# A change to a kernel

A Trainium2 kernel in raw Bass. Each change is traced through the code before it is run; then its result is given, and at the end why.

## The inputs

From the reference program:

~~~python
kernel_name = 'mk_gnn_preln_d1_gnn_r8_cac31f'
_drawn_inputs = setup_inputs
def setup_inputs(seed: int=0):
    np.random.seed(seed)
    _w = jnp.asarray
    def _rec_inputs():
        import jax
        import jax.numpy as jnp
        _gk = jax.random.key(seed)
        x = -0.0003713 + 1 * jax.random.normal(jax.random.fold_in(_gk, 1), (6250, 128), jnp.float32)
        _s = jax.random.randint(jax.random.fold_in(_gk, 2), (50000,), 0, 6250, jnp.int32)
        _d = jax.random.randint(jax.random.fold_in(_gk, 3), (50000,), 0, 6250, jnp.int32)
        _loop = jnp.arange(6250, dtype=jnp.int32)
        src = jnp.concatenate([_s, _d, _loop])
        dst = jnp.concatenate([_d, _s, _loop])
        _o = jnp.argsort(dst, stable=True)
        src = src[_o]
        dst = dst[_o]
        edge_type_8 = jax.random.randint(jax.random.fold_in(_gk, 12), (106250,), 0, 8, jnp.int32)
        return (x, src, dst, edge_type_8)
    x, src, dst, edge_type_8 = _rec_inputs()
    def _L0_gnn_setup():
        import jax, jax.numpy as jnp
        import numpy as np
        N_NODES = 12500
        N_EDGES = 75000
        DIM = 128
        NUM_RELS = 8
        key = jax.random.key(seed)
        k_x, k_ei, k_et, k_w, k_root = jax.random.split(key, 5)
        x = jax.random.normal(k_x, (N_NODES, DIM), dtype=jnp.float32)
        edge_index = jax.random.randint(k_ei, (2, N_EDGES), 0, N_NODES, dtype=jnp.int64)
        edge_type = jax.random.randint(k_et, (N_EDGES,), 0, NUM_RELS, dtype=jnp.int64)
        W = jax.random.normal(k_w, (NUM_RELS, DIM, DIM), dtype=jnp.float32) * 0.05
        W_root = jax.random.normal(k_root, (DIM, DIM), dtype=jnp.float32) * 0.05
        bias = jnp.zeros((DIM,), dtype=jnp.float32)
        return {'x': x, 'W': W, 'W_root': W_root, 'bias': bias, 'edge_index': edge_index, 'edge_type': edge_type}
    _L0_gnn_all = _L0_gnn_setup()
    _L0_gnn_in = {k: v for k, v in _L0_gnn_all.items() if k in ('W', 'W_root', 'bias')}
    del _L0_gnn_all
    return {'x': x, 'src': src, 'dst': dst, 'edge_type_8': edge_type_8, 'L0_gnn_W': _L0_gnn_in['W'], 'L0_gnn_W_root': _L0_gnn_in['W_root'], 'L0_gnn_bias': _L0_gnn_in['bias']}
def setup_inputs(seed=0):
    import zlib
    import numpy as np
    out = dict(_drawn_inputs(seed))
    spreads = {'L0_gnn_bias': (0.0, 0.1)}
    factors = {}
    for name, (base, spread) in spreads.items():
        noise = np.random.default_rng([zlib.crc32(name.encode()), seed]).standard_normal(out[name].shape)
        drawn = base * np.exp(spread * noise) if base else spread * noise
        out[name] = jnp.asarray(drawn.astype(out[name].dtype))
    for name, factor in factors.items():
        out[name] = (out[name] * factor).astype(out[name].dtype)
    return out
~~~

## The kernel

This version passes the check below. Parts that the changes do not touch are left out, as marked.

~~~python
from contextlib import ExitStack
from math import ceil, floor, sqrt
import numpy as np
import concourse.bass as bass
from concourse import mybir
P = 128
F = 128
R = 8
N = 6250
E = 106250
WHOLE = 48
SPARE = 5
RAW = P + SPARE
TILES = WHOLE + ceil((E - WHOLE * P) / RAW)
GT = 3
GROUPS = 5
IT = GT * GROUPS
BLK = 116
ITERS = ceil(TILES / IT)
BLOCKS = ceil(N / BLK)
LAG = 2
GALL = ceil(TILES / GT)
ENDG = (ITERS - 1) * GROUPS
LASTB = range(BLOCKS - LAG - 1, BLOCKS)
ENDB = LASTB[0] - 1
ENDI = ITERS - 2
EARLY = ENDI * GROUPS
LASTN = N - (BLOCKS - 1) * BLK
LC = N // P
REST = N - P * LC
REST_CUTS = (0, REST // 16 * 16, REST)
NORM_CUTS = [0, 4] + list(range(10, 47, 6)) + [LC + 1]
# ... lines 33 to 36 left out
RING = 5
LIVE = 4
SEG = BLK * R
RC = 126
RG = RC // GT
CHUNKS = ceil(TILES / RC)
ROWS_L = TILES - (CHUNKS - 1) * RC
PAD_DST = N
PAD_TYPE = 31
# ... lines 46 to 51 stand in the diff
    a, b = j * NODES_PER_TILE, (j + 1) * NODES_PER_TILE
    spread = lambda nodes: FLAT * sqrt(nodes * N / E)
    return max(0, floor(a - spread(a))), ceil(b + 1 + spread(b))
EDGES_L = E - start_of(TILES - 1)
WINDOWS = [window(j) for j in range(GT)]
WINN = WINDOWS[-1][1]
WIN = WINN * R
OHW = max(b - a for a, b in WINDOWS) * R
SPAN = RING * BLK
TRASH = ceil(BLOCKS * SEG / P) * P
INV_STEPS = 3
ADDS = R + 1
# ... lines 64 to 70 stand in the diff
NODE_BITS = 13
NOWHERE = 1023
HOLE = float(NOWHERE << NODE_BITS)
LOOPS = 16
SLOTS = 32
# ... lines 76 to 81 stand in the diff
assert WINN == 32 and BLOCKS == ITERS and GALL * GT == TILES and GALL == ENDG + 2 and CH * LOADS == BLOCKS
assert XG * GT > IT and XG <= 2 * GROUPS and N < 1 << NODE_BITS and WHOLE >= XG * GT and RC % GT == 0 and ROWS_L % GT == 0
def rgcn(nc, x, src, dst, etype, w, w_root, bias, out):
    f32, bf16, i32 = mybir.dt.float32, mybir.dt.bfloat16, mybir.dt.int32
    ALU, ACT, AX = mybir.AluOpType, mybir.ActivationFunctionType, mybir.AxisListType
    table = nc.dram_tensor("h_table", [N, F], f32, kind="Internal").ap()
    sums = nc.dram_tensor("segment_sums", [TRASH + P, VW], f32, kind="Internal").ap()
    with ExitStack() as ctx:
        def sb(name, shape, dt=f32):
            return ctx.enter_context(nc.sbuf_tensor(name, shape, dt))
# ... lines 92 to 119 left out
        ends = sb("ends", [RC, 2, RAW])
# ... lines 121 to 128 left out
        words_i = sb("words_i", [P, 2 * RC], i32)
        key_i = sb("key_i", [P, 2 * RC], i32)
        src_i = sb("src_i", [P, CHUNKS * RC], i32)
        key_f = sb("key_f", [P, CHUNKS * RC])
        loop_key = sb("loop_key", [GT * SLOTS, CHUNKS * RG])
# ... lines 134 to 140 stand in the diff
        loophot = sb("loophot", [GT * SLOTS, GROUPS, WIN], bf16)
        ring = sb("ring", [P, 2, R, SPAN + WINN])
        blk = sb("blk", [P, R, BLK])
# ... lines 144 to 165 left out
        dev = sb("dev", [P, GALL])
# ... lines 167 to 169 left out
        row_bad = sb("row_bad", [RC, 4, CHUNKS])
        row_ok = sb("row_ok", [RC, CHUNKS])
        row_gap = sb("row_gap", [RC, 4, CHUNKS])
        ext = sb("ext", [P, CHECKS])
        bad = sb("bad", [P, CHECKS])
# ... lines 175 to 214 left out
        src0_f, dst_conv, type_conv, src_conv = sem("src0_f"), sem("dst_conv"), sem("type_conv"), sem("src_conv")
        src0_T, heads_ready, base_T, laps_T = sem("src0_T"), sem("heads_ready"), sem("base_T"), sem("laps_T")
        src0_i, base_ready, minus_base_ready = sem("src0_i"), sem("base_ready"), sem("minus_base_ready")
        laps_ready, at_ready, near_step = sem("laps_ready"), sem("at_ready"), sem("near_step")
        off_step, prep_step = sem("off_step"), sem("prep_step")
        word_low = sem("word_low")
        words_full, words_T, words_sb, key_i_ready, src_ready, key_ready = (
            sem("words_full"), sem("words_T"), sem("words_sb"), sem("key_i_ready"), sem("src_ready"), sem("key_ready"))
        top_full, loops_T, loop_key_ready = sem("top_full"), sem("loops_T"), sem("loop_key_ready")
        idx_ready, onehot_ready, loophot_ready = sem("idx_ready"), sem("onehot_ready"), sem("loophot_ready")
        gathered = [sem(f"gathered{j}") for j in range(2 * IT)]
        group_summed, group_added = sem("group_summed"), sem("group_added")
# ... lines 227 to 233 left out
        check_step, bad_ready, bad_sum, flag_ready = sem("check_step"), sem("bad_ready"), sem("bad_sum"), sem("flag_ready")
# ... lines 235 to 243 left out
        def static(i, value=0):
            return isinstance(i, int) and i == value
        def tiles_in(i, q):
            return GT if not isinstance(i, int) else max(0, min(GT, TILES - i * IT - q * GT))
        def block_of(i, lag):
            return i - lag if not isinstance(i, int) or 0 <= i - lag < BLOCKS else None
        def slot_at(i):
            return IT if isinstance(i, int) and i in (1, 3) else 0
        def uses_of(i):
            return (i // 2 + 1) if isinstance(i, int) and i < AHEAD - 1 else i - 1
# ... lines 254 to 262 stand in the diff
            eng.sem_inc(passed, 1)
        def run_iterations(eng, iteration, end, before_loop=lambda: None):
            for i in range(0, STATICS):
                iteration(i)
            before_loop()
            with eng.Fori(STATICS, ENDI) as i:
                iteration(i)
            end()
# ... lines 271 to 274 left out
        lapsT = fin_flat[0:1, 0:GALL]
# ... lines 276 to 281 left out
        def _(sp):
# ... lines 283 to 285 left out
            def chunks(a, v):
                w, done = RAW + (a == 1), edges_in[a]
# ... lines 288 to 296 left out
            def load_x(k):
                at = slice(NORM_CUTS[k], min(NORM_CUTS[k + 1], LC))
# ... lines 299 to 313 left out
            for k in range(NORM_STEPS):
                at = slice(NORM_CUTS[k], min(NORM_CUTS[k + 1], LC))
# ... lines 316 to 444 left out
        def _(act):
# ... lines 446 to 448 left out
            def deviations(k):
                at = slice(NORM_CUTS[k], NORM_CUTS[k + 1])
                act.wait_ge(aggr_done, k + 1)
                nc.scalar.activation(std[:, at], mv[:, at, 1], ACT.Sqrt, bias=eps[:, :]).then_inc(std_ready, 1)
            def tile_deviations(q):
                at = slice(q * GT, (q + 1) * GT)
# ... lines 455 to 481 left out
            def words_to_sbuf(part):
                c0, n = PARTS[part]
                act.wait_ge(words_T, part + 1)
                if part:
                    act.wait_ge(src_ready, part)
                nc.scalar.activation(words_i[:, 0:n * RC], wordsT[:, 0:n * RC], ACT.Identity,
                                     bias=hole[:, :]).then_inc(words_sb, 1)
            def keys_to_float(part):
                c0, n = PARTS[part]
                act.wait_ge(key_i_ready, part + 1)
                nc.scalar.activation(key_f[:, c0 * RC:(c0 + n) * RC], key_i[:, 0:n * RC], ACT.Copy).then_inc(key_ready, 1)
            words_to_sbuf(0)
            keys_to_float(0)
            def tile_h(q):
                act.wait_ge(t_norm_ready, q + 1)
                for t in range(q * GT, (q + 1) * GT):
                    nc.scalar.activation(hg[:, t, :], hg[:, t, :], ACT.Relu, bias=t_nmr[:, t:t + 1],
# ... lines 499 to 504 stand in the diff
            def own(b):
                if static(b):
                    act.wait_ge(h_blocks_in, 16 * (LOADS * (len(BLK_CUTS) - 1) + 1))
# ... lines 508 to 543 left out
            def iteration(i):
                b = block_of(i, LAG)
                slot = slot_of(b) if b is not None else None
                for q in range(GROUPS):
# ... lines 548 to 561 left out
                    if b is not None:
# ... lines 563 to 566 left out
                        if q == 3:
                            own_to_sbuf(b)
                        if q == 4:
# ... lines 570 to 579 stand in the diff
                own(ENDB)
                stage(EARLY, 0, GROUPS)
                take_counts(ENDB, slot_of(ENDB))
                stage(EARLY + 1, 1, GROUPS)
                own_to_sbuf(ENDB)
# ... lines 585 to 590 left out
            def all_sources():
                act.wait_ge(src_ready, len(PARTS))
# ... lines 593 to 595 left out
            with act.If(general):
                def block_h(b, n):
# ... lines 598 to 606 left out
                    for r in range(R):
                        at = (r % (R // 2)) * BLK
# ... lines 609 to 614 left out
        def _(dve):
# ... lines 616 to 626 left out
            def moments(k):
                dve.wait_ge(x_in[k], 16 * (len(REST_CUTS) if k == NORM_STEPS - 1 else 1))
                for c in range(NORM_CUTS[k], NORM_CUTS[k + 1]):
                    last = nc.vector.bn_stats(stats[:, c, :], x_all[:, c, :])
# ... lines 631 to 634 left out
                for c in range(NORM_CUTS[k], NORM_CUTS[k + 1]):
                    last = nc.vector.bn_aggr(mv[:, c, :], stats[:, c, :])
                last.then_inc(aggr_done, 1)
            def scales(k):
                at = slice(NORM_CUTS[k], NORM_CUTS[k + 1])
# ... lines 640 to 644 left out
            def tile_moments(q):
                for t in range(q * GT, (q + 1) * GT):
                    dve.wait_ge(gathered[t], 16)
                    last = nc.vector.bn_stats(t_stats[:, t, :], hg[:, t, :])
                last.then_inc(t_stats_done, 1)
                dve.wait_ge(t_stats_done, q + 1)
                for t in range(q * GT, (q + 1) * GT):
                    last = nc.vector.bn_aggr(t_mv[:, t, :], t_stats[:, t, :])
                last.then_inc(t_aggr_done, 1)
            def tile_scales(q):
                at = slice(q * GT, (q + 1) * GT)
# ... lines 656 to 661 left out
            def group_heads():
                dve.wait_ge(dst_conv, 1)
                dve.wait_ge(ident_made, 2)
                nc.vector.tensor_tensor(heads[:, :, :], heads_of[:, :, 0].unsqueeze(1).to_broadcast([RC, CHUNKS, RG]),
                                        dst_of[:, :, 0].unsqueeze(2).to_broadcast([RC, CHUNKS, RG]),
                                        ALU.mult).then_inc(heads_ready, 1)
                nc.vector.tensor_copy(lead[:, :, :], heads_of[:, :, 0].unsqueeze(2)
                                      .to_broadcast([RC, RG, GT])).then_inc(heads_ready, 1)
            def first_ranks():
                dve.wait_ge(rows_made, 1)
                nc.vector.tensor_scalar(off1[:, :], row_at[:, :], WHOLE - 0.5, 1000.0, ALU.is_lt, ALU.mult).then_inc(off_step, 1)
                nc.vector.tensor_scalar(off2[:, :], row_at[:, :], TILES - 1.5, 1000.0, ALU.is_gt, ALU.mult).then_inc(off_step, 1)
                dve.wait_ge(off_step, 2)
                nc.vector.scalar_tensor_tensor(out=off[:, :], in0=off1[:, :], scalar=1.0, in1=off2[:, :],
                                               op0=ALU.add, op1=ALU.add).then_inc(off_step, 1)
# ... lines 677 to 679 left out
            def group_bases():
                dve.wait_ge(base_T, 2)
                nc.vector.tensor_scalar(minus_base[:, :], leadT, -1.0, None, ALU.mult).then_inc(minus_base_ready, 1)
                nc.vector.tensor_copy(base[:, :], baseT).then_inc(base_ready, 1)
# ... lines 684 to 687 left out
            def prep_done():
                dve.wait_ge(prep_step, steps[0])
            def run_ends(part):
# ... lines 691 to 696 stand in the diff
                if part == 0:
                    counted(nc.vector.memset(ends[0:WHOLE, 0, P:RAW], 0.0))
                    prep_done()
            def ranks_and_words(part):
                c0, n = PARTS[part]
                if part == 0:
                    dve.wait_ge(src_conv, 1)
                counted(nc.vector.scalar_tensor_tensor(out=loop_val[:, 0:n, :], in0=near_key[:, 0:n, :], scalar=ABOVE,
                                                       in1=ends[:, 0:n, :], op0=ALU.subtract, op1=ALU.mult))
                for k in range(n):
                    counted(nc.vector.scalar_tensor_tensor(
                        out=rank[:, k, :], in0=dst_of[:, c0 + k, 0:RAW], scalar=rank_from[:, c0 + k:c0 + k + 1],
                        in1=ends[:, k, :], op0=ALU.subtract, op1=ALU.mult))
                counted(nc.vector.scalar_tensor_tensor(out=words[:, 0:n, :], in0=near_key[:, 0:n, :],
                                                       scalar=float(1 << NODE_BITS), in1=e_rows[:, 0, c0:c0 + n, 0:RAW],
                                                       op0=ALU.mult, op1=ALU.add))
                prep_done()
                counted(nc.vector.scalar_tensor_tensor(out=words[:, 0:n, :], in0=ends[:, 0:n, :], scalar=1.0,
                                                       in1=words[:, 0:n, :], op0=ALU.add, op1=ALU.mult))
                prep_done()
            def spare_into_hole(part, k):
                c0, n = PARTS[part]
                counted(nc.vector.scalar_tensor_tensor(
                    out=fill[:, k % 2, 0:n, :], in0=rank[:, 0:n, 0:P], scalar=-(k + 1.0),
                    in1=words[:, 0:n, P + k:P + k + 1].to_broadcast([RC, n, P]), op0=ALU.is_equal, op1=ALU.mult))
                prep_done()
                last = nc.vector.tensor_tensor(words[:, 0:n, 0:P], words[:, 0:n, 0:P], fill[:, k % 2, 0:n, :], ALU.add)
                if k == SPARE - 1:
                    last.then_inc(words_full, 1)
                else:
                    counted(last)
                    prep_done()
            def loop_tops(part):
                c0, n = PARTS[part]
                for k in range(n):
                    counted(nc.vector.max(out=top[:, c0 + k, 0:8], in_=loop_val[:, k, :]))
                prep_done()
                for k in range(n):
                    counted(nc.vector.match_replace(out=loop_rest[:, k, :], in_to_replace=top[:, c0 + k, 0:8],
                                                    in_values=loop_val[:, k, :], imm_value=0.0))
                prep_done()
                for k in range(n):
                    last = nc.vector.max(out=top[:, c0 + k, 8:LOOPS], in_=loop_rest[:, k, :])
                last.then_inc(top_full, 1)
            def split_words(part):
                c0, n = PARTS[part]
                dve.wait_ge(words_sb, part + 1)
                if part:
                    dve.wait_ge(key_ready, part)
                nc.vector.tensor_scalar(key_i[:, 0:n * RC], words_i[:, 0:n * RC], NODE_BITS, None,
                                        ALU.arith_shift_right).then_inc(key_i_ready, 1)
                skip = WHOLE if part == 0 else 0
                dve.wait_ge(key_i_ready, part + 1)
                nc.vector.tensor_scalar(words_i[:, skip:n * RC], words_i[:, skip:n * RC],
                                        (1 << NODE_BITS) - 1, None, ALU.bitwise_and).then_inc(word_low, 1)
                dve.wait_ge(word_low, part + 1)
                nc.vector.tensor_scalar(src_i[:, c0 * RC + skip:(c0 + n) * RC], words_i[:, skip:n * RC],
                                        N - 1, None, ALU.min).then_inc(src_ready, 1)
            def loop_keys(part):
                c0, n = PARTS[part]
                dve.wait_ge(loops_T, part + 1)
                nc.vector.tensor_scalar(loop_key[:, c0 * RG:(c0 + n) * RG], loopsT[:, 0:n * RG],
                                        -1.0, ABOVE, ALU.mult, ALU.add).then_inc(loop_key_ready, 1)
            check_steps = [0]
            def checked(instruction):
                check_steps[0] += 1
                return instruction.then_inc(check_step, 1)
            def checks_done():
                dve.wait_ge(check_step, check_steps[0])
            def loops_differ(part):
                c0, n = PARTS[part]
                checked(nc.vector.scalar_tensor_tensor(out=unequal[:, 0:n, :], in0=e_rows[:, 0, c0:c0 + n, 0:RAW], scalar=HOLE,
                                                       in1=dst_of[:, c0:c0 + n, 0:RAW], op0=ALU.add, op1=ALU.subtract))
                checks_done()
                checked(nc.vector.tensor_tensor(unequal[:, 0:n, :], unequal[:, 0:n, :], ends[:, 0:n, :], ALU.mult))
                checks_done()
# ... lines 773 to 779 stand in the diff
                if 1 <= k < ZERO_STEPS:
                    clear_ring(k)
                if k == 5:
# ... lines 783 to 789 left out
            nc.vector.memset(ext[:, :], 0.0).then_inc(check_step, 1)
# ... lines 791 to 802 left out
            dve.wait_ge(key_ready, 1)
            dve.wait_ge(loop_key_ready, 1)
            def windows_in_ring():
                dve.wait_ge(low_made, 1)
                dve.wait_ge(base_ready, 1)
                nc.vector.tensor_tensor(dev[:, :], base[:, 0:GALL], low[:, 0:GALL], ALU.subtract).then_inc(near_step, 1)
# ... lines 809 to 812 left out
                nc.vector.tensor_scalar(near[:, EARLY:], near[:, EARLY:], float(BLK), None, ALU.max).then_inc(near_step, 1)
                dve.wait_ge(near_step, 3)
                nc.vector.tensor_tensor(near[:, :], near[:, :], low[:, 0:GALL], ALU.add).then_inc(near_step, 1)
                dve.wait_ge(laps_made, 1)
                dve.wait_ge(near_step, 4)
# ... lines 818 to 832 stand in the diff
                    nc.vector.tensor_scalar(onehot[:, t, 0:(e - a) * R].rearrange("p (r n) -> p r n", r=R), by_node[:, :, a:e],
                                            key_f[:, bass.ds(i * IT + t, 1)], None,
                                            ALU.is_equal).then_inc(onehot_ready, 1)
                    if between:
# ... lines 837 to 845 stand in the diff
                    dve.wait_ge(group_added, g)
                dve.wait_ge(group_summed, g + 1)
                nc.vector.tensor_tensor(ring[:, :, :, at], ring[:, :, :, at],
                                        acc[:, q, :, :].rearrange("p a (r n) -> p a r n", r=R),
                                        ALU.add).then_inc(group_added, 1)
            def finish_sums(b, groups):
                dve.wait_ge(group_added, groups)
                def fold():
                    k = b // RING
                    nc.vector.tensor_tensor(ring[:, :, :, 0:WINN], ring[:, :, :, 0:WINN], ring[:, :, :, SPAN:],
                                            ALU.add).then_inc(fold_done, 1)
# ... lines 857 to 859 left out
                    nc.vector.memset(ring[:, :, :, SPAN:], 0.0).then_inc(fold_done, 1)
# ... lines 861 to 868 left out
            def make_block(b):
                slot = bass.ds((b % RING) * BLK, BLK)
                dve.wait_ge(own_T, b + 1)
                for half, z_done in ((0, z_low), (1, z_high)):
# ... lines 873 to 877 left out
                    nc.vector.scalar_tensor_tensor(out=own_part, in0=ring[:, 1, rs, slot], scalar=LOOP_FLAG / 2,
                                                   in1=ownT.unsqueeze(1).to_broadcast([P, R // 2, BLK]),
                                                   op0=ALU.is_ge, op1=ALU.mult).then_inc(own_part_made, 1)
# ... lines 881 to 883 left out
                    nc.vector.tensor_tensor(blk[:, rs, :], ring[:, 0, rs, slot], own_part, ALU.add).then_inc(blk_made, 1)
            def inverse_counts(b):
                def without_flag():
                    dve.wait_ge(cnt_sb, b + 1)
                    nc.vector.tensor_scalar(unflag[:, :], cnt[:, :], LOOP_FLAG / 2, 1.0 - LOOP_FLAG, ALU.is_ge,
                                            ALU.mult).then_inc(inv_step, 1)
                def at_least_one():
                    dve.wait_ge(inv_step, INV_STEPS * b + 1)
                    nc.vector.scalar_tensor_tensor(out=cnt1[:, :], in0=cnt[:, :], scalar=1.0, in1=unflag[:, :],
                                                   op0=ALU.max, op1=ALU.add).then_inc(inv_step, 1)
                def inverse():
# ... lines 895 to 901 stand in the diff
                x_b = x_all[0:BLK, bass.ds(b, 1), :].rearrange("p a f -> p (a f)")
                def term(k):
                    def step():
                        done = y_ready if k == ADDS - 1 else term_added
                        if k == 0:
# ... lines 907 to 909 left out
                            nc.vector.tensor_tensor(x_b, zp[0:BLK, 0:F], x_b, ALU.add).then_inc(done, 1)
# ... lines 911 to 918 left out
                        at = (r % (R // 2)) * F
                        nc.vector.scalar_tensor_tensor(out=x_b, in0=fin[0:BLK, r // (R // 2), at:at + F],
                                                       scalar=inv[:, r:r + 1], in1=x_b,
                                                       op0=ALU.mult, op1=ALU.add).then_inc(done, 1)
                    return step
# ... lines 924 to 929 stand in the diff
                    if done is not None:
                        if q == 1:
                            between = inverse_counts(done)
                        if q >= 2:
                            between = add_terms(done, range((q - 2) * 3, (q - 1) * 3))
# ... lines 935 to 940 left out
                    if isinstance(g, int) and g + 1 < XG:
                        tile_scales(g + 1)
                    if static(i):
                        if q == 0:
# ... lines 945 to 987 stand in the diff
                checked(nc.vector.tensor_tensor(row_gap[:, 2, :], dst_of[:, :, RAW], dst_of[:, :, 0], ALU.subtract))
# ... lines 989 to 994 stand in the diff
                for j in (0, 2):
                    for to, side in ((from_node, 0), (to_node, 1)):
                        checked(nc.vector.scalar_tensor_tensor(out=to[:, :], in0=in_group[:, j:j + 1],
# ... lines 998 to 1003 stand in the diff
                checked(nc.vector.tensor_scalar(row_bad[:, 3, :], row_gap[:, 3, :], SPARE + 0.5, None, ALU.is_lt))
                checks_done()
# ... lines 1006 to 1025 stand in the diff
                for step in steps:
                    step()
            def add_last_terms(b):
                x_b = x_all[0:BLK, b, :]
                dve.wait_ge(z_root, b + 1)
                nc.vector.tensor_tensor(x_b, zp[0:BLK, 0:F], x_b, ALU.add).then_inc(term_added, 1)
                dve.wait_ge(z_low, b + 1)
                dve.wait_ge(inv_step, INV_STEPS * (b + 1))
                for r in range(R):
# ... lines 1035 to 1037 left out
                    if r == 0:
                        dve.wait_ge(y_ready, b)
                        nc.vector.tensor_scalar(even[:, :], z, inv[:, r:r + 1], None, ALU.mult).then_inc(term_added, 1)
                    else:
                        to = x_b if r % 2 else even[:, :]
                        dve.wait_ge(term_added, terms_before(b) + r)
                        nc.vector.scalar_tensor_tensor(out=to, in0=z, scalar=inv[:, r:r + 1], in1=to,
                                                       op0=ALU.mult, op1=ALU.add).then_inc(term_added, 1)
                dve.wait_ge(term_added, terms_before(b + 1))
# ... lines 1047 to 1087 stand in the diff
                def chained(ins, k):
                    ins.then_inc(g_step, 1)
                    dve.wait_ge(g_step, k)
                    settled(dve)
# ... lines 1092 to 1130 left out
                def block_means(b, n, first_step):
# ... lines 1132 to 1136 left out
                    for r in range(R):
                        last = nc.vector.tensor_scalar(g_s[0:n, r, 0:F], g_s[0:n, r, 0:F], g_c[0:n, r:r + 1], None, ALU.mult)
# ... lines 1139 to 1147 left out
        def _(pe):
# ... lines 1149 to 1157 left out
            def word_transposes(part):
                c0, n = PARTS[part]
                pe.wait_ge(words_full, part + 1)
                for k in range(n):
                    last = nc.tensor.transpose(wordsT[:, k * RC:(k + 1) * RC], words[:, k, 0:P], ident[0:RC, 0:RC])
                last.then_inc(words_T, 1)
            def loop_transposes(part):
                c0, n = PARTS[part]
                pe.wait_ge(top_full, part + 1)
                pe.wait_ge(words_sb, part + 1)
                for k in range(n):
                    for j in range(GT):
                        last = nc.tensor.matmul(loopsT[j * SLOTS:(j + 1) * SLOTS, k * RG:(k + 1) * RG],
                                                top[:, c0 + k, :], heads_of[:, :, j], start=True, stop=True,
                                                tile_position=(0, j * SLOTS))
                last.then_inc(loops_T, 1)
# ... lines 1174 to 1210 left out
            def count_transposes(b):
# ... lines 1212 to 1214 left out
                for r in range(R):
                    last = nc.tensor.transpose(cntT[:, r:r + 1], cnt_row[:, r, :], ident[0:1, 0:1])
                last.then_inc(cnt_T, 1)
            def relations(b, r0, r1, done):
# ... lines 1219 to 1222 left out
                for r in range(r0, r1):
                    at = (r % (R // 2)) * F
                    last = nc.tensor.matmul(fin[0:BLK, r // (R // 2), at:at + F], blk[:, r, :], w_sb[:, r, :],
                                            start=True, stop=True)
                if done is not None:
                    last.then_inc(done, 1)
# ... lines 1229 to 1232 left out
                pe.wait_ge(cnt_sb, b + 1)
                root(BLK, True).then_inc(z_root, 1)
            def iteration(i):
# ... lines 1236 to 1245 stand in the diff
                        count_laps()
                    if static(i, 2) and q == 0:
                        pe.wait_ge(at_ready, 1)
# ... lines 1249 to 1254 left out
                    if b is not None:
                        if q == 2:
                            own_transpose(b)
                        if q == 3:
# ... lines 1259 to 1270 stand in the diff
                b1, b2, b3 = LASTB
                sums_of(ENDI, 0, GT)
                relations(ENDB - 1, R // 2 - 1, R // 2, z_low)
                root_of(ENDB - 1)
# ... lines 1275 to 1289 left out
                pe.wait_ge(group_added, EARLY + 3)
# ... lines 1291 to 1307 left out
            with pe.If(general):
# ... lines 1309 to 1314 left out
                def block_out(b, n):
# ... lines 1316 to 1318 left out
                    for r in range(R):
                        at = (r % (R // 2)) * BLK
                        last = nc.tensor.transpose(fin[:, r // (R // 2), at:at + n], g_s[0:n, r, 0:F], ident[0:n, 0:n])
# ... lines 1322 to 1331 left out
def kernel(**inputs):
# ... lines 1333 to 1336 left out
    for name in _INS:
        a = np.ascontiguousarray(inputs[name])
        arrays[f"in_{name}"] = a
        args.append(nc.dram_tensor(f"in_{name}", a.shape, mybir.dt.from_np(a.dtype), kind="ExternalInput").ap())
# ... lines 1341 to 1344 left out
~~~

## The check

Each version is built for the chip and then run in the instruction-level simulator with its race detector on. The run must end, and the outputs must be finite and agree with the reference within bounds. A version can fail by a data race, a semaphore race, a deadlock, NaN or inf, wrong values, a read of memory that it has not written, or a refusal by the build. The simulator fills memory that was never written with NaN and refuses most reads of bytes that still belong to an earlier tile.

## Change 1, to the kernel above

~~~diff
--- before.py
+++ after.py
@@ -46,6 +46,7 @@
 EPS = 1e-5
 NODES_PER_TILE = N * RAW / E
 FLAT = 6.0
+PLACES = 8
 def start_of(t):
     return t * P if t <= WHOLE else WHOLE * P + (t - WHOLE) * RAW
 def window(j):
@@ -64,7 +65,6 @@
 VW = F + 4
 XG = 8
 AHEAD = LAG + 3
-STATICS = LAG + 5
 ZERO_CUTS = [0, 3200, 4800, 6400, 8000, 2 * R * (SPAN + WINN)]
 ZERO_STEPS = len(ZERO_CUTS) - 1
 H_STORES = 16 * (NORM_STEPS + len(REST_CUTS) - 1)
@@ -76,6 +76,10 @@
 ABOVE = 4096.0
 LOOP_FLAG = 1024.0
 PARTS = ((0, 1), (1, 2), (3, 2), (5, 2))
+PART_GROUPS = [c0 * RG for c0, n in PARTS]
+PART_FROM = 3
+PART_ITERS = 4
+STATICS = PART_FROM + PART_ITERS * (len(PARTS) - 1) + 2
 CHECKS = 4 * len(PARTS) + 5
 RAW_TILES = ceil(E / P)
 RAW_LAST = E - (RAW_TILES - 1) * P
@@ -134,7 +138,7 @@
         base = sb("base", [P, CHUNKS * RG])
         near = sb("near", [P, GALL])
         laps = sb("laps", [P, GALL])
-        at_i = sb("at_i", [1, GALL], i32)
+        at_i = sb("at_i", [1, ITERS, PLACES], i32)
         idx = sb("idx", [P, IT], i32)
         hg = sb("hg", [P, 2 * IT, F])
         onehot = sb("onehot", [P, IT, OHW])
@@ -254,9 +258,10 @@
         def from_x(i, q):
             return isinstance(i, int) and i * GROUPS + q < XG
         def part_at(i, q, step_i, step_q):
-            if not isinstance(i, int) or q != step_q or not (i - step_i) % 2 or not 1 <= i - step_i <= 2 * len(PARTS) - 3:
+            if not isinstance(i, int) or q != step_q:
                 return None
-            return (i - step_i + 1) // 2
+            part, rest = divmod(i - PART_FROM - step_i, PART_ITERS)
+            return part + 1 if rest == 0 and 0 <= part < len(PARTS) - 1 else None
         def terms_before(b):
             return (ADDS - 1) * b + (max(0, b - ENDB) if isinstance(b, int) else 0)
         def settled(eng):
@@ -499,6 +504,8 @@
                                          scale=t_rstd[:, t:t + 1]).then_inc(t_h_ready, 1)
             def stage(g, q, ahead):
                 act.wait_ge(group_summed, g + 1)
+                if isinstance(g, int) and g + ahead in PART_GROUPS:
+                    act.wait_ge(src_ready, PART_GROUPS.index(g + ahead) + 1)
                 settled(act)
                 nc.scalar.activation(idx[:, q * GT:(q + 1) * GT], src_i[:, bass.ds((g + ahead) * GT, GT)],
                                      ACT.Copy).then_inc(idx_ready, 1)
@@ -570,10 +577,10 @@
                             counts_to_sbuf(b)
                             clear(b, slot, 1)
                             clear(b, slot, 0)
-                    if part_at(i, q, 1, 2) is not None:
-                        words_to_sbuf(part_at(i, q, 1, 2))
-                    if part_at(i, q, 1, 4) is not None:
-                        keys_to_float(part_at(i, q, 1, 4))
+                    if part_at(i, q, 3, 2) is not None:
+                        words_to_sbuf(part_at(i, q, 3, 2))
+                    if part_at(i, q, 3, 4) is not None:
+                        keys_to_float(part_at(i, q, 3, 4))
             def end():
                 b1, b2, b3 = LASTB
                 stage(EARLY - 1, GROUPS - 1, GROUPS)
@@ -691,6 +698,8 @@
                 c0, n = PARTS[part]
                 d = dst_of[:, c0:c0 + n, :]
                 dve.wait_ge(type_conv, c0 + n)
+                if part:
+                    checks_done()
                 counted(nc.vector.tensor_tensor(ends[:, 0:n, :], d[:, :, 0:RAW], d[:, :, 1:RAW + 1], ALU.subtract))
                 counted(nc.vector.tensor_tensor(near_key[:, 0:n, :], d[:, :, 0:RAW], e_rows[:, 2, c0:c0 + n, 0:RAW], ALU.add))
                 prep_done()
@@ -773,7 +782,7 @@
             def extremes(part):
                 c0, n = PARTS[part]
                 for k, (v, op) in enumerate(((ends, ALU.max), (ends, ALU.min), (unequal, ALU.max), (unequal, ALU.min))):
-                    checked(nc.vector.tensor_reduce(ext[0:RC, 4 * part + k:4 * part + k + 1], v[:, 0:n, :], AX.XY, op))
+                    checked(nc.vector.tensor_reduce(ext[0:RC, k * len(PARTS) + part:k * len(PARTS) + part + 1], v[:, 0:n, :], AX.XY, op))
             nc.vector.memset(top[:, :, :], 0.0).then_inc(top_made, 1)
             for k in range(NORM_STEPS):
                 moments(k)
@@ -818,15 +827,25 @@
                 nc.vector.tensor_scalar(laps[:, :], near[:, :], laps_at[:, 0:1], None, ALU.is_ge).then_inc(laps_ready, 1)
             def places():
                 dve.wait_ge(laps_T, 1)
-                nc.vector.scalar_tensor_tensor(out=at_i[:, :], in0=lapsT, scalar=-float(SPAN), in1=near[0:1, :],
-                                               op0=ALU.mult, op1=ALU.add).then_inc(at_ready, 1)
+                for p0, p1 in ((2, GROUPS), (GROUPS, (ITERS - 1) * GROUPS), ((ITERS - 1) * GROUPS, GALL + 2)):
+                    rows, cols = slice(p0 // GROUPS, (p1 - 1) // GROUPS + 1), slice(p0 % GROUPS, (p1 - 1) % GROUPS + 1)
+                    span = lambda v: v.rearrange("p (i q) -> p i q", q=cols.stop - cols.start)
+                    last = nc.vector.scalar_tensor_tensor(out=at_i[:, rows, cols], in0=span(lapsT[:, p0 - 2:p1 - 2]),
+                                                          scalar=-float(SPAN), in1=span(near[0:1, p0 - 2:p1 - 2]),
+                                                          op0=ALU.mult, op1=ALU.add)
+                last.then_inc(at_ready, 1)
                 dve.wait_ge(at_ready, 1)
                 dve.wait_ge(ring_cleared, ZERO_STEPS)
             by_node = iota[:, :].rearrange("p (r n) -> p r n", r=R)
+            def places_of(i, q0=0, q1=GROUPS):
+                at = [dve.alloc_register(f"at{i if isinstance(i, int) else 'loop'}_{q}") for q in range(q0, q1)]
+                dve.load(at, at_i[0:1, bass.ds(i, 1), q0:q1].rearrange("p a q -> p (a q)"))
+                return q0 * [None] + [dve.snap(reg, donate=True, min_val=0, max_val=SPAN - 1) for reg in at]
             def onehots(i, q, n, between):
                 g = i * GROUPS + q
-                if not static(i):
-                    dve.wait_ge(group_summed, g - GROUPS + 1)
+                if isinstance(g, int) and g in PART_GROUPS:
+                    dve.wait_ge(key_ready, PART_GROUPS.index(g) + 1)
+                    dve.wait_ge(loop_key_ready, PART_GROUPS.index(g) + 1)
                 for j in range(n):
                     t = q * GT + j
                     a, e = WINDOWS[j]
@@ -837,9 +856,8 @@
                         between.pop(0)()
                 nc.vector.tensor_scalar(loophot[:, q, :], iota[0:GT * SLOTS, :], loop_key[:, bass.ds(g, 1)], None,
                                         ALU.is_equal).then_inc(loophot_ready, 1)
-            def add_group(g, q, n, cleared_slots):
-                start = dve.value_load(at_i[0:1, bass.ds(g, 1)], min_val=0, max_val=SPAN - 1)
-                at = bass.ds(start, WINN)
+            def add_group(g, q, place, cleared_slots=None):
+                at = bass.ds(place, WINN)
                 if cleared_slots is not None:
                     dve.wait_ge(slot_clear, cleared_slots)
                 if not static(g):
@@ -895,7 +913,6 @@
                     if not static(b):
                         dve.wait_ge(y_ready, b)
                     dve.wait_ge(inv_step, INV_STEPS * b + 2)
-                    settled(dve)
                     nc.vector.reciprocal(inv[:, :], cnt1[:, :]).then_inc(inv_step, 1)
                 return [without_flag, at_least_one, inverse]
             def add_terms(b, terms):
@@ -924,6 +941,7 @@
                 return [term(k) for k in terms]
             def iteration(i):
                 b, done = block_of(i, LAG), block_of(i, LAG + 1)
+                at = None if static(i) else places_of(i)
                 for q in range(GROUPS):
                     g = i * GROUPS + q
                     between = []
@@ -945,43 +963,53 @@
                             windows_in_ring()
                         if q == 1:
                             places()
-                    if not (isinstance(g, int) and (g < 2 or g - 2 >= GALL)):
-                        at = (i - 1, q + 3) if q < 2 else (i, q - 2)
-                        add_group(g - 2, at[1], tiles_in(*at), 2 * (done + 1) if q == 2 and done is not None else None)
+                            at = places_of(i, 2)
+                    if not isinstance(g, int) or g >= 2:
+                        add_group(g - 2, (q - 2) % GROUPS, at[q], 2 * (done + 1) if q == 2 and done is not None else None)
                     if q == 1 and b is not None:
                         finish_sums(b, min(i * GROUPS, GALL) if isinstance(i, int) else i * GROUPS)
                     if q == 3 and b is not None:
                         make_block(b)
                     if part_at(i, q, 0, 0) is not None:
                         run_ends(part_at(i, q, 0, 0))
-                    if part_at(i, q, 0, 1) is not None:
-                        ranks_and_words(part_at(i, q, 0, 1))
                     if part_at(i, q, 0, 2) is not None:
                         loops_differ(part_at(i, q, 0, 2))
-                    if part_at(i, q, 0, 3) is not None:
-                        spare_into_hole(part_at(i, q, 0, 3), 0)
-                        spare_into_hole(part_at(i, q, 0, 3), 1)
                     if part_at(i, q, 0, 4) is not None:
-                        spare_into_hole(part_at(i, q, 0, 4), 2)
-                        spare_into_hole(part_at(i, q, 0, 4), 3)
+                        extremes(part_at(i, q, 0, 4))
                     if part_at(i, q, 1, 0) is not None:
-                        spare_into_hole(part_at(i, q, 1, 0), 4)
-                    if part_at(i, q, 1, 1) is not None:
-                        loop_tops(part_at(i, q, 1, 1))
+                        ranks_and_words(part_at(i, q, 1, 0))
                     if part_at(i, q, 1, 2) is not None:
-                        extremes(part_at(i, q, 1, 2))
-                    if part_at(i, q, 1, 3) is not None:
-                        split_words(part_at(i, q, 1, 3))
-                    if part_at(i, q, 1, 4) is not None:
-                        loop_keys(part_at(i, q, 1, 4))
-                    if static(i, 0) and q == 3:
+                        spare_into_hole(part_at(i, q, 1, 2), 0)
+                    if part_at(i, q, 2, 0) is not None:
+                        spare_into_hole(part_at(i, q, 2, 0), 1)
+                    if part_at(i, q, 2, 2) is not None:
+                        spare_into_hole(part_at(i, q, 2, 2), 2)
+                    if part_at(i, q, 2, 4) is not None:
+                        loop_tops(part_at(i, q, 2, 4))
+                    if part_at(i, q, 3, 0) is not None:
+                        spare_into_hole(part_at(i, q, 3, 0), 3)
+                        spare_into_hole(part_at(i, q, 3, 0), 4)
+                    if part_at(i, q, 3, 3) is not None:
+                        split_words(part_at(i, q, 3, 3))
+                    if part_at(i, q, 3, 4) is not None:
+                        loop_keys(part_at(i, q, 3, 4))
+                    if static(i, 2) and q == 0:
                         loops_differ(0)
-                    if static(i, 0) and q == 4:
+                    if static(i, 2) and q == 4:
                         extremes(0)
-            def check_order():
-                cols, c1 = [], 4 * len(PARTS)
-                for part in range(len(PARTS)):
-                    cols += [(0.5, ALU.is_gt), (-1.5, ALU.is_lt), (0.5, ALU.is_gt), (-0.5, ALU.is_lt)]
+                    if static(i, STATICS - 2) and q == 1:
+                        row_gaps()
+                    if static(i, STATICS - 2) and q == 2:
+                        row_limits()
+                    if static(i, STATICS - 1):
+                        if q == 0:
+                            rows_in_order()
+                        if q == 1:
+                            places_in_order()
+                        if q == 2:
+                            whole_order()
+            C1 = 4 * len(PARTS)
+            def row_gaps():
                 checked(nc.vector.tensor_reduce(in_group[:, :], heads_of.rearrange("p g j -> p j g"), AX.X, ALU.add))
                 for k, (at, than) in enumerate(((0, minus_base), (RAW - 1, minus_base))):
                     checked(nc.vector.tensor_tensor(row_gap[:, k, :], dst_of[:, :, at], than[:, :], ALU.add))
@@ -989,6 +1017,7 @@
                 checked(nc.vector.tensor_tensor(row_gap[:, 3, :], dst_of[:, :, P], rank_from[:, :], ALU.subtract))
                 checked(nc.vector.tensor_scalar(row_ok[:, :], row_at[:, :], TILES - 0.5, None, ALU.is_lt))
                 checks_done()
+            def row_limits():
                 for to, side in ((from_node, 0), (to_node, 1)):
                     checked(nc.vector.tensor_scalar(to[:, :], in_group[:, 1:2], float(WINDOWS[1][side]), None, ALU.mult))
                 checks_done()
@@ -998,6 +1027,7 @@
                                                                scalar=float(WINDOWS[j][side]), in1=to[:, :],
                                                                op0=ALU.mult, op1=ALU.add))
                     checks_done()
+            def rows_in_order():
                 checked(nc.vector.tensor_scalar(row_bad[:, 0, :], row_gap[:, 0, :], from_node[:, 0:1], None, ALU.is_lt))
                 checked(nc.vector.tensor_scalar(row_bad[:, 1, :], row_gap[:, 1, :], to_node[:, 0:1], None, ALU.is_ge))
                 checked(nc.vector.tensor_scalar(row_bad[:, 2, :], row_gap[:, 2, :], LOOPS + 0.5, None, ALU.is_gt))
@@ -1006,20 +1036,26 @@
                 checked(nc.vector.tensor_tensor(row_bad[:, :, :], row_bad[:, :, :],
                                                 row_ok[:, :].unsqueeze(1).to_broadcast([RC, 4, CHUNKS]), ALU.mult))
                 checks_done()
-                checked(nc.vector.tensor_reduce(ext[0:RC, c1:c1 + 1], row_bad[:, :, :], AX.XY, ALU.max))
-                cols.append((0.5, ALU.is_gt))
-                for values, op, limit in ((dev[:, :], ALU.max, LIVE * BLK - WINN + 0.5), (dev[:, :], ALU.min, -0.5),
-                                          (dev[:, EARLY:], ALU.min, BLK - 0.5), (base[:, 0:1], ALU.max, 0.5)):
-                    c = len(cols)
-                    checked(nc.vector.tensor_reduce(ext[:, c:c + 1], values, AX.X, op))
-                    cols.append((limit, ALU.is_gt if op == ALU.max else ALU.is_lt))
-                assert len(cols) == CHECKS
+                checked(nc.vector.tensor_reduce(ext[0:RC, C1:C1 + 1], row_bad[:, :, :], AX.XY, ALU.max))
+            PLACE_LIMITS = ((dev[:, :], ALU.max, LIVE * BLK - WINN + 0.5), (dev[:, :], ALU.min, -0.5),
+                            (dev[:, EARLY:], ALU.min, BLK - 0.5), (base[:, 0:1], ALU.max, 0.5))
+            def places_in_order():
+                for c, (values, op, limit) in enumerate(PLACE_LIMITS):
+                    checked(nc.vector.tensor_reduce(ext[:, C1 + 1 + c:C1 + 2 + c], values, AX.X, op))
                 checks_done()
-                for c, (limit, cmp) in enumerate(cols):
-                    last = nc.vector.tensor_scalar(bad[:, c:c + 1], ext[:, c:c + 1], limit, None, cmp)
+            def whole_order():
+                n = len(PARTS)
+                limits = [(k * n, (k + 1) * n, limit, cmp) for k, (limit, cmp) in enumerate(
+                    ((0.5, ALU.is_gt), (-1.5, ALU.is_lt), (0.5, ALU.is_gt), (-0.5, ALU.is_lt)))]
+                limits.append((C1, C1 + 1, 0.5, ALU.is_gt))
+                limits += [(C1 + 1 + c, C1 + 2 + c, limit, ALU.is_gt if op == ALU.max else ALU.is_lt)
+                           for c, (values, op, limit) in enumerate(PLACE_LIMITS)]
+                for c, e, limit, cmp in limits:
+                    last = nc.vector.tensor_scalar(bad[:, c:e], ext[:, c:e], limit, None, cmp)
                 checked(last)
                 checks_done()
                 nc.vector.tensor_reduce(bad1[:, :], bad[:, :], AX.X, ALU.max).then_inc(bad_ready, 1)
+            def parts_ready():
                 dve.wait_ge(key_ready, len(PARTS))
                 dve.wait_ge(loop_key_ready, len(PARTS))
             def in_turn(steps):
@@ -1047,41 +1083,42 @@
                 nc.vector.tensor_tensor(x_b, even[:, :], x_b, ALU.add).then_inc(y_ready, 1)
             def end():
                 b1, b2, b3 = LASTB
+                at, at_last = places_of(ENDI), places_of(ITERS - 1, 0, GALL + 2 - (ITERS - 1) * GROUPS)
                 onehots(ENDI, 0, GT, [])
-                add_group(EARLY - 2, 3, GT, None)
+                add_group(EARLY - 2, 3, at[0])
                 onehots(ENDI, 1, GT, inverse_counts(ENDB - 1))
-                add_group(EARLY - 1, 4, GT, None)
+                add_group(EARLY - 1, 4, at[1])
                 finish_sums(ENDB, EARLY)
                 finish_sums(b1, EARLY)
                 onehots(ENDI, 2, GT, add_terms(ENDB - 1, range(0, 3)))
-                add_group(EARLY, 0, GT, 2 * ENDB)
+                add_group(EARLY, 0, at[2], 2 * ENDB)
                 onehots(ENDI, 3, GT, add_terms(ENDB - 1, range(3, 6)))
                 make_block(ENDB)
-                add_group(EARLY + 1, 1, GT, None)
+                add_group(EARLY + 1, 1, at[3])
                 in_turn(add_terms(ENDB - 1, range(6, ADDS)))
                 onehots(ENDI, 4, GT, inverse_counts(ENDB))
                 for q in range(2):
                     onehots(ITERS - 1, q, GT, [])
                 add_last_terms(ENDB)
-                add_group(EARLY + 2, 2, GT, None)
+                add_group(EARLY + 2, 2, at[4])
                 make_block(b1)
-                add_group(EARLY + 3, 3, GT, None)
+                add_group(EARLY + 3, 3, at_last[0])
                 in_turn(inverse_counts(b1))
                 dve.wait_ge(bad_sum, 1)
                 nc.vector.tensor_scalar(flag[:, :], badT, 1.0, None, ALU.min).then_inc(flag_ready, 1)
                 add_last_terms(b1)
-                add_group(EARLY + 4, 4, GT, None)
+                add_group(EARLY + 4, 4, at_last[1])
                 finish_sums(b2, ENDG)
                 make_block(b2)
                 in_turn(inverse_counts(b2))
-                add_group(ENDG, 0, GT, None)
+                add_group(ENDG, 0, at_last[2])
                 add_last_terms(b2)
-                add_group(ENDG + 1, 1, GT, None)
+                add_group(ENDG + 1, 1, at_last[3])
                 finish_sums(b3, GALL)
                 make_block(b3)
                 in_turn(inverse_counts(b3))
                 add_last_terms(b3)
-            run_iterations(dve, iteration, end, check_order)
+            run_iterations(dve, iteration, end, parts_ready)
             dve.wait_ge(flag_ready, 1)
             general = dve.value_load(flag[0:1, 0:1], min_val=0, max_val=1)
             with dve.If(general):
@@ -1236,10 +1273,10 @@
                 b, done = block_of(i, LAG), block_of(i, LAG + 1)
                 for q in range(GROUPS):
                     n = tiles_in(i, q)
-                    if part_at(i, q, 1, 3) is not None:
-                        pe.wait_ge(words_sb, part_at(i, q, 1, 3) + 1)
-                    if part_at(i, q, 2, 0) is not None:
-                        pe.wait_ge(loop_key_ready, part_at(i, q, 2, 0) + 1)
+                    if part_at(i, q, 3, 3) is not None:
+                        pe.wait_ge(words_sb, part_at(i, q, 3, 3) + 1)
+                    if part_at(i, q, 4, 0) is not None:
+                        pe.wait_ge(loop_key_ready, part_at(i, q, 4, 0) + 1)
                     if n:
                         sums_of(i, q, n)
                     if static(i) and q == 0:
@@ -1259,12 +1296,12 @@
                             count_transposes(b)
                         if q == 4:
                             relations(b, 0, R // 2 - 1, None)
-                    if part_at(i, q, 1, 1) is not None:
+                    if part_at(i, q, 3, 1) is not None:
                         pe.wait_ge(group_added, i * GROUPS + q - 2)
-                        word_transposes(part_at(i, q, 1, 1))
-                    if part_at(i, q, 1, 3) is not None:
+                        word_transposes(part_at(i, q, 3, 1))
+                    if part_at(i, q, 3, 3) is not None:
                         pe.wait_ge(group_added, i * GROUPS + q - 2)
-                        loop_transposes(part_at(i, q, 1, 3))
+                        loop_transposes(part_at(i, q, 3, 3))
             def check_sum():
                 pe.wait_ge(loop_key_ready, len(PARTS))
             def end():
~~~

### Trace

**Step 1, hunks in order.**
- Constants: `PLACES = 8`, `PART_GROUPS`, `PART_FROM = 3`, `PART_ITERS = 4`, new `STATICS`.
- `at_i` goes from `[1, GALL]` to `[1, ITERS, PLACES]`.
- `part_at` gets a new schedule.
- ACT `stage` gains a `src_ready` wait. `words_to_sbuf` and `keys_to_float` move to step 3.
- `run_ends` gains `checks_done()`.
- `extremes` uses new `ext` columns.
- `places` becomes three writes. `places_of` loads several registers at once.
- `onehots` loses its `group_summed` wait and gains `key_ready` and `loop_key_ready` waits.
- `add_group` takes a register value. `inverse` loses `settled(dve)`.
- The DVE iteration spreads each part over four iterations. The order check is split into five functions, with `parts_ready` before the loop.
- DVE `end` uses `at` and `at_last`. PE's part steps move.

**Step 2, numbers.** TILES = 48 + ceil(100106/133) = 801. ITERS = 54, BLOCKS = 54, GALL = 267, ENDI = 52, EARLY = 260, CHUNKS = 7, RG = 42. PART_GROUPS = [0, 42, 126, 210]. STATICS = 3 + 12 + 2 = 17. CHECKS = 21.

**Step 3, do the three writes of `at_i` tile the groups?** Place p = g + 2 belongs in row p//5, column p%5.
- (2,5): row 0, columns 2..4, source 0:3, three elements.
- (5,265): rows 1..52, columns 0..4, source 3:263, 260 = 52*5.
- (265,269): row 53, columns 0..3, source 263:267, four elements.

The shapes agree. Each instruction has one PSUM input (`lapsT`) and one SBUF input (`near`), which VectorE allows. Only the last carries `at_ready`. The Trainium skill gives VectorE a strict FIFO queue and has an engine-attached increment fire on completion, so the count comes after the last of three in-order writes.

**Step 4, are the reads inside what was written?** `places_of(0, 2)` runs after `places()`, which contains `dve.wait_ge(at_ready, 1)`, and reads row 0, columns 2..4. It returns `[None, None, r, r, r]`. Iteration 0 uses `at[q]` only when `g >= 2`, so never a None. Iterations 1..51 read columns 0..4 of their own row. `end` reads row 52 in full and row 53 columns 0..3. Unwritten cells (columns 5..7, row 0 columns 0..1, row 53 column 4) are never loaded.

The right group? At (i,q) the group added is g-2, whose place is g, row i, column q. The acc slot `(q - 2) % GROUPS` gives 3, 4, 0, 1, 2. In `end`, EARLY-2 = 258 is place 260, `at[0]`; EARLY+3 = 263 is place 265, `at_last[0]`; ENDG+1 = 266 is place 268, `at_last[3]`. All match. A start of at most 579 plus 32 is 611, inside ring width 612.

**Step 5, registers.** Names `at{i}_{q}` are unique over iterations 0..16, loop, 52 and 53. At most nine are live, in `end`, but 97 are allocated in all. Whether the build recycles them is decided by unseen builder code. The snap is taken inside the loop body after each load, so no stale value is carried over an iteration.

**Step 6, does removing `dve.wait_ge(group_summed, g - GROUPS + 1)` expose `onehot`?** Group g overwrites the slot of g-5 and needs group_summed >= g-4. The previous step ran `add_group(g - 3)`, which waits `group_summed` to g-2. For g = 5, `add_group(2)` waited for 3 against the needed 1. In `end`, `onehots(ITERS - 1, 1)` is g = 266 and needs 262; `add_group(EARLY + 1)` waited for exactly 262. The tightest case holds with no margin. `loophot` uses the same slot and sum.

**Step 7, are parts ready before their groups?** Part 1 runs at i = 3, 4, 5, 6; part 2 at 7..10; part 3 at 11..14. Group 42 is (8,2), and waits `key_ready` 2 and `loop_key_ready` 2, both produced at i = 6. Groups 126 and 210 fall in the dynamic loop (first g = 85), where the integer test never fires. `parts_ready` waits for four of each before the loop. On ACT, g + ahead = 42 with ahead 5 is g = 37, after `split_words(1)` at (6,3); `all_sources` waits for all parts, in the place of a before-loop function. The stage call inside the iteration is left out.

**Step 8, part buffers reused.**
- `ends`: its readers `loops_differ` and `extremes` are `checked`. Part 0's now run at (2,0) and (2,4), and `run_ends(1)` at (3,0) waits with the new `checks_done()`. `ranks_and_words` readers are counted and followed by `prep_done()`.
- `unequal`: covered by that same wait.
- `words`: PE's transpose reads it. `split_words` waits `words_sb`, which follows `words_T`, before the next part's `ranks_and_words`.
- `loop_rest`: the uncounted last max reaches DVE again by `top_full`, PE, `loops_T` and `loop_keys`.
- `fill`: k = 4 of a part is followed by `words_full` and the same chain.
- `loop_tops` now precedes spare 3 and 4, and shares no buffer with them.

`loops_differ` now comes before `ranks_and_words`, which supplied the `src_conv` wait. For part 0 that wait was made in the preamble, and later parts never had one of their own.

**Step 9, a deadlock among PE, ACT and DVE at step 3?** Take i = 6. DVE (6,0) finishes `words_full`. PE (6,1) waits group_added 29; DVE at g = 30 has added group 28, count 29. ACT (6,2) copies the words. PE (6,3) waits `words_sb` before `sums_of`, which ACT gives without needing that sum. DVE (6,3) splits, its `add_group` having waited only for group 31's sum. PE then waits group_added 31, already met, and transposes the loops. DVE (6,4) waits group 32's sum, then `loops_T`. PE (7,0) waits `loop_key_ready`. No cycle. The q positions are unchanged, so PSUM slots are borrowed in the same windows.

**Step 10, the order check.** `extremes` writes columns k*4+part, 0..15; rows write 16; places write 17..20. `whole_order` covers 0..20, so `bad` is fully written, with limits matching the k order. `extremes(3)` is at (11,4), before (16,2). Each stage that consumes the previous one's result follows a `checks_done()`: the one after the reductions stays in `places_in_order`. `C1` and `PLACE_LIMITS` are bound before `run_iterations` is called.

**Step 11, `settled(dve)` removed.** Its body is an increment of `passed`. The data edge for `reciprocal` is `dve.wait_ge(inv_step, INV_STEPS * b + 2)`, which stays. Whether anything counts `passed` is in lines left out; no printed wait names it.

**Step 12, longer static part.** Static i now reaches 16. `uses_of` gives i-1 and `slot_at` gives 0 for i >= 4, as for symbolic i. The static fold branch is left out. SBUF grows by 1728 - 1068 = 660 bytes per partition.

**Step 13, weighing.** No printed line yields a failure. The riskiest new access is the `onehot` overwrite without its own wait, closed by `dve.wait_ge(group_summed, g + 1)` in the preceding `add_group`. What is left is register allocation, the unseen fold branch and the unseen readers of `passed`. The forecast is a pass.

Verdict before the run: it passes the check (chance of passing: 80 in 100).

### Result

The version passed the check. It also gave the right result on a Trainium2 chip.

## Why change 1 passed

A near version failed with a data race:

~~~text
RaceCondition: Single-core race (core 0)
WRITE(ends) without proper synchronization with prior op READ(ends) which is DVE instruction #315, but this WRITE is only synchronized with DVE instructions through #313.
Prior Instruction I-2187 : DVE TensorReduce out=[dt.float32@ext_set+4:[[21, 126], [1, 1]]] in=[dt.float32@ends_set:[[266, 126], [133, 1], [1, 133]]] op=AluOpType.min axis=AxisListType.XY  update:S[check_step]++1
[cut]
~~~

From that version to this one:

~~~diff
--- before.py
+++ after.py
@@ -699,4 +699,6 @@
                 d = dst_of[:, c0:c0 + n, :]
                 dve.wait_ge(type_conv, c0 + n)
+                if part:
+                    checks_done()
                 counted(nc.vector.tensor_tensor(ends[:, 0:n, :], d[:, :, 0:RAW], d[:, :, 1:RAW + 1], ALU.subtract))
                 counted(nc.vector.tensor_tensor(near_key[:, 0:n, :], d[:, :, 0:RAW], e_rows[:, 2, c0:c0 + n, 0:RAW], ALU.add))
~~~

The place where the near version broke was the reuse of `ends`. `loops_differ(0)` and `extremes(0)` moved to iteration 2, at q = 0 and q = 4, and `run_ends(1)` overwrites `ends` at iteration 3, q = 0. Both are VectorE instructions. The message shows the checker's rule for two VectorE instructions like these: being earlier on the same engine is not enough, and the later write must be synchronized with the earlier read.

Without the added line, the checker named a write of `ends` against a `TensorReduce` with `AluOpType.min` over `[133, 1]` of `ends`, output offset 4. In `extremes`, k = 1 with part 0 gives column 1*4 + 0 = 4, so the reader is `extremes(0)`; the writer is likely the first subtraction of `run_ends(1)`. The reduce increments `check_step`, and `if part: checks_done()` waits for that count.

For parts 1 and 2 the readers are followed, before the next `run_ends`, by waits such as `dve.wait_ge(key_i_ready, part + 1)` on later VectorE increments. In the kernel before the change `extremes(0)` ran at iteration 0, q = 4, and `run_ends(1)` at iteration 1, q = 0, also one group step later; there the warm-up steps of `tile_moments` and `tile_scales`, with waits like `dve.wait_ge(t_stats_done, q + 1)`, likely ordered it. The calls are partly left out. By iteration 3, g is 15, past `g + 1 < XG`.

The trace in hindsight. The forecast was right. Step 8 decided it: it paired the `checked` readers at (2,0) and (2,4) with `run_ends(1)` at (3,0) and the new `checks_done()`. Step 13 ranked the `onehot` overwrite as riskiest; the near run shows the `ends` overwrite was at least as exposed. Recounted and right: the three `at_i` spans 3 + 260 + 4 = 267, 97 registers, the tight case g = 266 needing 262, and 660 bytes. The pass settles the doubts of steps 5, 11 and 12 for the simulator: register allocation, the unseen readers of `passed`, and the fold branch. Steps 11 and 12 rested on left-out lines, as did the guess in step 7 about where `all_sources` is called; step 5 rested on unseen builder code. The chip run gave the right result.

To carry over. When work on a shared scratch buffer is rescheduled within VectorE, check for each VectorE reader of the old contents that the next writer waits, directly or through another engine that waited for it, on an increment made by that reader or by a later VectorE compute instruction, or that an explicit drain stands between them, since the checker does not accept queue position alone; look hardest at the first part, whose readers stand apart from the later parts' chain.
